# A change to a kernel

A Trainium2 kernel in raw Bass. Each change is traced through the code before it is run; then its result is given, and at the end why.

## The inputs

From the reference program:

~~~python
kernel_name = 'mk_adaln_d1_jaxref_r8_271a69'
~~~

The reference program's inputs, by name, type and shape:

~~~text
L0_attn_y_all: float32 [1, 2048, 128]
L0_attn_Wq: float32 [128, 128]
L0_attn_bq: float32 [128]
L0_attn_Wk: float32 [128, 128]
L0_attn_bk: float32 [128]
L0_attn_Wv: float32 [128, 128]
L0_attn_bv: float32 [128]
L0_attn_Wo: float32 [128, 128]
L0_attn_bo: float32 [128]
L0_ffn_w_router: float32 [128, 16]
L0_ffn_b_router: float32 [16]
L0_ffn_w1: float32 [512, 128]
L0_ffn_b1: float32 [512]
L0_ffn_w2: float32 [128, 512]
L0_ffn_b2: float32 [128]
L0_c: float32 [1, 128]
L0_wmod: float32 [128, 768]
~~~

## The kernel

This version passes the check below. Parts that the changes do not touch are left out, as marked.

~~~python
from contextlib import ExitStack
import concourse.bass as bass
from concourse import mybir
ALU = mybir.AluOpType
ACT = mybir.ActivationFunctionType
AX = mybir.AxisListType
F32 = mybir.dt.float32
F32R = mybir.dt.float32r
BF16 = mybir.dt.bfloat16
P = 128
GT = 4
GW = GT * P
EPS = 1e-5
FAR = -1e30
FURTHEST = 3e38
WAKE = 32
Q = 32
RING = 6
SCORE_BANKS = 3
VECTOR_SPLITS = ()
SCALAR_NORMS = (2, 3, 4, 5, 6, 7)
VECTOR_HALVES = ()
HIDES_FROM = 1
ONE_TURNS = (1, 2, 3)
SWUNG = (0, 1, 2)
UNDER = -87.33
SCORED_AHEAD = (0, 1, 2, 4, 5, 6)
FIRST_MAXES = ("a0", "a1", "a2", "a3")
TENSOR_PLAN = """
z0 z10 z1 f0 f1 z2 z6 q0 z4 z3 a0 a1 a2 a3 n1 p1 z7 b0 p0 q1 s0 p2 z5 a4 a5 s1 s2 s3 a6 n2 a7 w0 a8 a9 w1 w2
w3 a10 a11 p4 z9 p6 z8 b1 q2 o0 s4 n3 a12 p5 a13 s5 s6 a14 s7 a15 a16 w4 s8 a17 s9 a18 w5 a19 q3 a20 s10 a21
w6 a22 s11 a23 w7 a24 w8 b2 w9 w10 a25 s12 a26 w11 s13 s14 a27 a28 s15 a29 s16 o1 s17 s18 a30 w12 a31 w13 s19
a32 w14 a33 s20 a34 s21 s22 a35 w15 a36 w16 a37 w17 a38 n4 w18 a39 w19 s23 w20 b3 r0 w21 s24 s25 s26 w22 w23
s27 s28 o2 m0 w24 s29 w25 s30 s31 n5 h0 w26 s32 w27 s33 r1 w28 s34 s35 w29 h1 s36 s37 z11 m1 w30 w31 n6 h2 h3
s38 w32 w33 s39 r2 d0 h4 w34 w35 w36 w37 w38 w39 h5 d1 o3 d2 d3 h6 m2 h7 d4 h8 d5 h9 d6 n7 h10 d7 r3 h11 d8
h12 d9 y0 m3 h13 y1 v12 v13 d10 d11 h14 v14 h15 v15 d12 y2 d13 d14 d15 t0 y3 t1
"""
SCALAR_PLAN = """
z0 z2 j0 z1 z3 j1 q0 z6 z4 z11 n1 a2 z9 q1 e0 z5 e1 e2 e3 n2 z13 c0 z12 a3 q2 z8 e4 n3 e5 e6 e7 e8 e9 q3 e10
e11 e12 e13 c1 e14 e15 e16 e17 e18 e19 z7 a4 e20 n4 e21 a5 e22 e23 e24 e25 c2 e26 e27 e28 m0 e29 e30 n5 e31
e32 h0 e33 e34 a6 z14 m1 e35 h1 e36 n6 h2 e37 e38 e39 h3 c3 h4 h5 y0 m2 h6 h7 a7 h8 n7 y1 h9 h10 h11 m3 h12
h13 y2 h14 h15 y3 z15
"""
VECTOR_PLAN = """
j0 j1 z1 a0 a1 z2 g1 u0 z3 u1 g2 v1 z10 s0 s1 s2 s3 q0 n1 b0 g3 q1 s4 z5 s5 s6 s7 s8 s9 s10 s11 n2 b1 x0 s12
s13 s14 q2 s15 s16 n3 s17 s18 i8 s19 i9 s20 s21 i10 s22 s23 s24 i11 b2 s25 s26 g4 s27 s28 s29 x1 z6 s30 g5 s31
s32 s33 s34 s35 s36 i20 i21 q3 s37 s38 n4 s39 i22 i23 b3 m0 c0 x2 h0 n5 g6 m1 c1 i36 i37 h1 h2 n6 h3 i38 m2
i39 c2 h4 h5 x3 g7 h6 h7 h8 h9 n7 h10 m3 c3 h11 k12 k13 f0 f1 k14 k15 f2 f3 t0 t1
"""
GPSIMD_PLAN = """
z0 z1 z7 z8 j0 j1 p1 p2 z6 u0 l0 l1 l2 p3 z13 z4 u1 l4 l5 z10 l6 l7 l8 l9 l10 z11 u2 l12 l13 l14 l15 l16 l17
p4 l18 p5 l19 l20 l21 z9 l22 u3 l24 l25 l26 l27 l28 l29 l30 l31 l32 p6 k0 l33 l34 k1 l35 k2 l36 l37 l38 k3 k4
k5 p7 k6 k7 k8 k9 z12 k10 k11
"""
def adaln_attention_sparse_ffn(nc, x_in, wq_in, bq_in, wk_in, bk_in, wv_in, bv_in, wo_in, bo_in,
                               wr_in, br_in, w1_in, b1_in, w2_in, b2_in, c_in, wmod_in, out):
    _, T, D = x_in.shape
    HID = w1_in.shape[0]
    NBLK = wr_in.shape[1]
    TOPK = NBLK // 4
    BLK = HID // NBLK
    NT = T // P
    NG = T // GW
    NH = HID // P
    PADS = 8 - TOPK
    KEYS = NBLK + PADS
    PER = P // NBLK
    QSCALE = float(D) ** -0.5
    assert D == P and wq_in.shape[1] == P and HID == GW and NG == 4
    chunk_of = [(g, r, c) for g in range(NG) for r in range(GT) for c in range(g + 1)]
    def chunk_no(g, r, c):
        return sum(GT * (k + 1) for k in range(g)) + r * (g + 1) + c
    def chunk_width(g, r, c):
        return GW if c < g else P * (r + 1)
    tile_of = [(g, j) for g in range(NG) for j in range(GT * (g + 1))]
    def tile_no(g, j):
        return sum(GT * (k + 1) for k in range(g)) + j
    from_col = [P * max(0, j - GT * g) for g, j in tile_of]
    TILES = len(tile_of)
    def whole(t):
        return from_col[t] == GW - P
    def vector_splits(t):
        return t in VECTOR_SPLITS
    def splits_to(t, by_vector):
        return sum(vector_splits(k) == by_vector and not whole(k) for k in range(t + 1))
    def scalar_applies(n):
        return n in SCALAR_NORMS
    turn_of, turns = {}, 0
    for word in TENSOR_PLAN.split():
        if word[0] in "aboh" and word not in FIRST_MAXES:
            turn_of[word] = turns
            turns += 2 if word[0] == "o" else 1
    def result_part(g):
        return slice(0, GW if g < NG - 1 else GW // 2)
    def run(plan, steps):
        for word in plan.split():
            steps[word[0]](int(word[1:]))
    with ExitStack() as ctx:
        def sb(name, shape, dt=F32):
            return ctx.enter_context(nc.sbuf_tensor(name, shape, dt))
        def sem(name):
            return ctx.enter_context(nc.semaphore(name))
        bank = [ctx.enter_context(nc.psum_tensor(f"bank{i}", [P, GW], F32)) for i in range(8)]
        score_bank = bank[0:3]
        turn_bank = bank[3:5]
        ctx_bank, norm_bank, proj_bank = bank[5], bank[6], bank[7]
# ... lines 107 to 109 left out
        z_hi, z_lo = sb("z_hi", [P, NT, D], F32R), sb("z_lo", [P, NT, D], F32R)
        zt_hi, zt_lo = sb("zt_hi", [P, T], F32R), sb("zt_lo", [P, T], F32R)
        g_hi, g_lo = sb("g_hi", [P, T], F32R), sb("g_lo", [P, T], F32R)
# ... lines 113 to 134 left out
        w1 = sb("w1", [P, NH, P])
        w1_t = sb("w1_t", [P, HID])
        w2, w2_gated = sb("w2", [P, HID]), sb("w2_gated", [P, HID])
# ... lines 138 to 146 left out
        BQ, BK = range(2)
        silu = sb("silu", [P, 3])
        mod, one_cb = sb("mod", [P, 6]), sb("one_cb", [P, 1])
        SA, CA, GA, GB, SB_, CB = range(6)
        MOD_TILE = (0, 1, 2, 5, 3, 4)
# ... lines 152 to 158 left out
        filler = sb("filler", [P, P], BF16)
# ... lines 160 to 165 left out
        cmax = sb("cmax", [P, NT, NG])
        nmax = sb("nmax", [P, NG, 2 * P])
# ... lines 168 to 193 left out
            sem(n) for n in ("wqk_mm", "wqk_t_s", "fold_mm", "fold_hi_s", "fold_lo_s"))
        wv_mm, wv_t_s, back_mm, ga_row_s, back_s, back_bias_s = (
            sem(n) for n in ("wv_mm", "wv_t_s", "back_mm", "ga_row_s", "back_s", "back_bias_s"))
        w1_turned, w1_t_s, w1_mm, w1_full_s, w1_bias_s, w1_hi_s, w1_lo_s = (
            sem(n) for n in ("w1_turned", "w1_t_s", "w1_mm", "w1_full_s", "w1_bias_s", "w1_hi_s", "w1_lo_s"))
        w2_turned, w2_hi_s, w2_lo_s, wr_mm, wr_full_s, wr_s = (
            sem(n) for n in ("w2_turned", "w2_hi_s", "w2_lo_s", "wr_mm", "wr_full_s", "wr_s"))
        stats, power_s = sem("stats"), sem("power_s")
        xn_by_act, xn_by_dve = sem("xn_by_act"), sem("xn_by_dve")
        nmax_s, score_hid = sem("nmax_s"), sem("score_hid")
        dve_step, pool_step = sem("dve_step"), sem("pool_step")
        xt_mm, nt_hi_s, nt_lo_s, z_tok_s = sem("xt_mm"), sem("nt_hi_s"), sem("nt_lo_s"), sem("z_tok_s")
        q_mm, q_hi_s, q_lo_s = sem("q_mm"), sem("q_hi_s"), sem("q_lo_s")
        turn_mm, turn_out, first_max_mm, first_max = (sem(n) for n in ("turn_mm", "turn_out", "first_max_mm", "first_max"))
        scored, p_hi_s, p_full_s, p_bank_s = sem("scored"), sem("p_hi_s"), sem("p_full_s"), sem("p_bank_s")
        p_lo_pool, p_lo_dve, pv_done = sem("p_lo_pool"), sem("p_lo_dve"), sem("pv_done")
        ctx_out = sem("ctx_out")
        logits_mm, keys_s, chosen_s, chosen_turned, keep_s = (
            sem(n) for n in ("logits_mm", "keys_s", "chosen_s", "chosen_turned", "keep_s"))
        hid_hi_s, hid_lo_dve, hid_lo_pool = (sem(n) for n in ("hid_hi_s", "hid_lo_dve", "hid_lo_pool"))
        y_mm, y_out, y_turned, res_s = (sem(n) for n in ("y_mm", "y_out", "y_turned", "res_s"))
# ... lines 215 to 218 left out
        row = lambda v: v.rearrange("(o n) -> o n", o=1)
        def grp(a, g):
            return a[:, g * GW:(g + 1) * GW]
        def tile(a, n):
            return a[:, n * P:(n + 1) * P]
        def dealt(a):
            return a.rearrange("p (q m) -> p m q", m=NH)
        def tokens(a, g):
            return a[:, g * GT:(g + 1) * GT, :]
        def norm_rows(n):
            return xn1[:, n] if n < NG else xn2[:, n % 2]
        def norm_half(n, first, second):
            return grp(first if n < NG else second, n % NG)
        def norm_applied(n):
            if n == 0:
                return first_applied, GT
            by_act = scalar_applies(n)
            return xn_by_act if by_act else xn_by_dve, sum(scalar_applies(k) == by_act for k in range(1, n + 1))
        def one_turn(g):
            return g in ONE_TURNS
        def masked_by_tensor(g):
            return g < 1
        def vector_halves(n):
            return n in VECTOR_HALVES or n // NH in shut_by_tensor
        def hid_lo_done(n):
            by_vector = vector_halves(n)
            return hid_lo_dve if by_vector else hid_lo_pool, sum(vector_halves(k) == by_vector for k in range(n + 1))
        def hides(t):
            g, j = tile_of[t]
            return g >= HIDES_FROM and j >= GT * g
        def hidden_to(t):
            return sum(hides(k) for k in range(t + 1))
        def score_free(t):
            if whole(t):
                return p_hi_s, t + 1
            by_vector = vector_splits(t)
            return p_lo_dve if by_vector else p_full_s, splits_to(t, by_vector)
        def split_done(t):
            by_vector = vector_splits(t)
            return p_lo_dve if by_vector else p_lo_pool, splits_to(t, by_vector)
        def turned_bank(word, k=0):
            return turn_bank[(turn_of[word] + k) % 2]
        def filled(word, k=0):
            return turn_mm, turn_of[word] + k + 1
        def emptied(word, k=0):
            return turn_out, turn_of[word] + k + 1
        def first_max_bank(k):
            return (score_bank[2], score_bank[1], turn_bank[0], turn_bank[1])[k]
        value_cols = norm_bank[:, 0:P]
        back_cols, gate_cols = (norm_bank[:, k * P:(k + 1) * P] for k in (0, 1))
        up_bank, down_bank, router_cols = ctx_bank, ctx_bank, ctx_bank[:, 0:NBLK]
        def first_bank(i):
            return (norm_bank, turn_bank[1])[i]
        def y_bank(n):
            return (proj_bank, proj_bank, score_bank[1], proj_bank)[n]
        def result_bank(n):
            return (ctx_bank, score_bank[2], ctx_bank, score_bank[2])[n]
        def row_bank(i):
            return (norm_bank, score_bank[0])[i]
        def highest(g):
            return sums_bank(g)[:, GW // 2 + GT * NBLK:GW // 2 + GT * NBLK + GT]
        def sums_bank(g):
            return norm_bank if g < NG - 1 else score_bank[0]
        def store_row(queue, i):
            t = GT // 2 + i
            queue.wait_ge(row_res_s, i + 1)
            queue.dma_start(out_tiles[NG - 1][:, t:t + 1, :],
                            res[:, (NG - 1) % 2, t * P:(t + 1) * P].rearrange("p (i d) -> p i d", d=D)).then_inc(stored[NG - 1], 16)
        block = ctx.enter_context(nc.Block())
        @block.sync
        def _(sp):
            def load(dst, src, done):
                sp.dma_start(dst, src).then_inc(done, 16)
            def load_column(n, src, done):
                load(cols[:, n:n + 1], src.rearrange("(p o) -> p o", o=1), done)
            def load_x(g):
                load(tokens(x, g), x_tiles[g], x_in_s[g])
            def load_bias(n, src, done):
                load(bias_pad[0:1, n, :], row(src), done)
            for i in range(2):
                load(x[:, 2 * i:2 * i + 2, :], x_tiles[0][:, 2 * i:2 * i + 2, :], x_in_s[0] if i else x_first_s)
            load(wk[:], wk_in, wk_in_s)
            sp.wait_ge(pads_made, 1)
            load_bias(BQ, bq_in, bias_qk_in_s)
            load_bias(BK, bk_in, bias_qk_in_s)
            load_x(1)
            load(wmod[:, 2 * D:], wmod_in[:, 2 * D:], mod2_in_s)
            load(w1[:], w1_in.rearrange("(p m) d -> p m d", p=P), w1_in_s)
            load(wv[:], wv_in, wv_in_s)
            load_x(2)
            load(w2[:], w2_in, w2_in_s)
            load(wo[:], wo_in, wo_in_s)
            load_column(BV, bv_in, bv_in_s)
            load(bo_row[:], row(bo_in), bo_in_s)
            load_column(B2, b2_in, b2_in_s)
            load_x(3)
            load(b1_row[:], row(b1_in), b1_in_s)
            load(wr[:], wr_in, wr_in_s)
            load(br_row[:], row(br_in), wr_in_s)
            for n in range(NG):
                g, part = n, result_part(n)
                sp.wait_ge(res_s, n + 1)
                sp.dma_start(out_tiles[g][:, part.start // P:part.stop // P, :],
                             res[:, g % 2, part].rearrange("p (i d) -> p i d", d=D)).then_inc(stored[g], 16)
            store_row(sp, 1)
            for g in range(NG):
                sp.wait_ge(stored[g], 16 if g < NG - 1 else 48)
        @block.gpsimd
        def _(pool):
            steps = [0]
            def ahead(ins):
                steps[0] += 1
                ins.then_inc(pool_step, 1)
            def step(ins):
                ahead(ins)
                pool.wait_ge(pool_step, steps[0])
            def power(n):
                k, g = n // NG, n % NG
                t = slice(g * GT, g * GT + GT)
                pool.wait_ge(stats, n + 1)
                if scalar_applies(n):
                    ahead(pool.tensor_scalar(neg_mean[:, k, t], mv[:, k, t, 0], -1.0, None, ALU.mult))
                step(pool.tensor_scalar(rstd[:, k, t], mv[:, k, t, 1], EPS, None, ALU.add))
                last = pool.tensor_tensor(rstd[:, k, t], rstd[:, k, t], pow_half[:], ALU.pow)
                if scalar_applies(n):
                    step(last)
                    last = pool.tensor_tensor(mean_rstd[:, k, t], neg_mean[:, k, t], rstd[:, k, t], ALU.mult)
                last.then_inc(power_s, 1)
            def first_half_power(i):
                t = slice(2 * i, 2 * i + 2)
                pool.wait_ge(stats if i else first_stats, 1)
                step(pool.tensor_scalar(rstd[:, 0, t], mv[:, 0, t, 1], EPS, None, ALU.add))
                pool.tensor_tensor(rstd[:, 0, t], rstd[:, 0, t], pow_half[:, 0:2], ALU.pow).then_inc(power_s if i else first_power, 1)
            def token_halves(g):
                pool.wait_ge(*norm_applied(g))
                step(pool.tensor_copy(tokens(z_hi, g), norm_rows(g)))
                pool.tensor_tensor(tokens(z_lo, g), norm_rows(g), tokens(z_hi, g).bitcast(F32),
                                   ALU.subtract).then_inc(z_tok_s, 1)
            def gates():
                both = slice(GA, GB + 1)
                step(pool.tensor_scalar(half_sign[:], mod[:, both], 0.0, 0.5, ALU.is_ge, ALU.subtract))
                step(pool.tensor_tensor(gate[:, both], mod[:, both], half_sign[:], ALU.mult))
                step(pool.tensor_scalar(gate[:, both], gate[:, both], 4.0, 0.5, ALU.mult, ALU.max))
                step(pool.tensor_tensor(gate[:, both], gate[:, both], half_sign[:], ALU.mult))
                pool.tensor_scalar(ga_wide[:], ident[:], 0.0, gate[:, GA:GA + 1], ALU.mult, ALU.add).then_inc(gate_s, 1)
                pool.wait_ge(b2_in_s, 16)
                step(pool.tensor_scalar(gbb2[:], gate[:, GB:GB + 1], cols[:, B2:B2 + 1], None, ALU.mult))
                pool.tensor_scalar(gbb2_wide[:], ident[:], 0.0, gbb2[:], ALU.mult, ALU.add).then_inc(gate_s, 1)
            def prepare(i):
                if i == 0:
                    pool.memset(pow_half[:], -0.5)
# ... lines 370 to 422 left out
            def split(t):
                s, w, n = t % RING, from_col[t], splits_to(t, False)
                pool.wait_ge(p_full_s, n)
                pool.tensor_tensor(p_lo[:, s, w:], p_full[:, n % 2, w:], p_hi[:, s, w:].bitcast(F32),
                                   ALU.subtract).then_inc(p_lo_pool, 1)
            def hidden_low(n):
                m = n % NH
                pool.wait_ge(hid_hi_s, n + 1)
                pool.tensor_tensor(hid_lo[:, m, :], hid_full[:, n % 2, :], hid_hi[:, m, :].bitcast(F32),
                                   ALU.subtract).then_inc(hid_lo_pool, 1)
            run(GPSIMD_PLAN, {"z": prepare, "j": first_half_power, "p": power, "u": token_halves, "l": split, "k": hidden_low})
        @block.scalar
        def _(act):
# ... lines 436 to 440 left out
            def prepare(i):
# ... lines 442 to 491 left out
                elif i == 8:
                    act.wait_ge(w2_turned, 1)
                    nc.scalar.copy(w2_full[:], down_bank[:])
                    nc.scalar.copy(w2t_hi[:], down_bank[:]).then_inc(w2_hi_s, 1)
            def apply(n):
                k = n // NG
                act.wait_ge(power_s, n + 1)
                if n == 0 or n == NG:
                    act.wait_ge(ones_made, n // NG + 1)
                elif n >= NG + 2:
                    act.wait_ge(xt_mm, n - 1)
                for i in range(GT):
                    t = n % NG * GT + i
                    last = nc.scalar.activation(norm_rows(n)[:, i, 1:], x[:, t, 1:], ACT.Identity,
                                                bias=mean_rstd[:, k, t:t + 1], scale=rstd[:, k, t:t + 1])
                last.then_inc(xn_by_act, 1)
            def first_high(i):
                half = slice(i * GW // 2, (i + 1) * GW // 2)
                act.wait_ge(xt_mm if i else first_turned, 1)
                nc.scalar.copy(zt_hi[:, half], first_bank(i)[:, 0:GW // 2]).then_inc(nt_hi_s if i else first_hi, 1)
            def norm_high(n):
                act.wait_ge(xt_mm, n + 1)
                nc.scalar.copy(norm_half(n, zt_hi, h_hi), norm_bank[:]).then_inc(nt_hi_s, 1)
            def q_high(g):
                act.wait_ge(q_mm, g + 1)
                nc.scalar.copy(grp(g_hi, g), proj_bank[:]).then_inc(q_hi_s, 1)
            def exps(t):
                s, w = t % RING, from_col[t]
                src = score_bank[t % SCORE_BANKS][:, w:]
                if hides(t):
                    act.wait_ge(score_hid, hidden_to(t))
                else:
                    act.wait_ge(scored, t + 1)
                if t >= RING:
                    act.wait_ge(pv_done, t - RING + 1)
                if whole(t):
                    nc.scalar.activation(p_last[:], src, ACT.Exp).then_inc(p_hi_s, 1)
                    return
                nc.scalar.activation(p_hi[:, s, w:], src, ACT.Exp).then_inc(p_hi_s, 1)
                if vector_splits(t):
                    nc.scalar.activation(src, src, ACT.Exp).then_inc(p_bank_s, 1)
                else:
                    n = splits_to(t, False)
                    if n > 2:
                        act.wait_ge(p_lo_pool, n - 2)
                    nc.scalar.activation(p_full[:, n % 2, w:], src, ACT.Exp).then_inc(p_full_s, 1)
            def ctx_copy(g):
                act.wait_ge(pv_done, tile_no(g + 1, 0))
                if g >= 1:
                    act.wait_ge(*filled(f"o{g - 1}", 1))
                nc.scalar.copy(ctx_sb[:], ctx_bank[:]).then_inc(ctx_out, 1)
            def keep_copy(g):
                act.wait_ge(chosen_turned, g + 1)
                if g in shut_by_tensor:
                    nc.scalar.copy(shut[:], norm_bank[:, 0:GW // 2].bitcast(BF16)).then_inc(keep_s, 1)
                else:
                    keeps, chose = grp(keep, g), norm_bank[:, 0:GW // 2].bitcast(BF16)
                    if g in SWUNG:
                        keeps = keeps.rearrange("c (i b t) -> c b i t", i=GT, b=GT)
                        chose = chose.rearrange("c (b i t) -> c b i t", i=GT, b=GT)
                    nc.scalar.copy(keeps, chose).then_inc(keep_s, 1)
            def hidden(n):
                by_tensor = n // NH in shut_by_tensor
                act.wait_ge(*(filled if by_tensor else emptied)(f"h{n}"))
                if n >= NH:
                    act.wait_ge(y_mm, n - NH + 1)
                if by_tensor:
                    half = GW // 2
                    nc.scalar.activation(hid_hi[:, n % NH, 0:half], turned_bank(f"h{n}")[:, 0:half], ACT.Relu).then_inc(hid_hi_s, 1)
                    nc.scalar.activation(hid_last[:, n % NH, :], turned_bank(f"h{n}")[:, half:], ACT.Relu).then_inc(hid_last_s, 1)
                    return
                nc.scalar.copy(hid_hi[:, n % NH, :], hid_full[:, n % 2, :]).then_inc(hid_hi_s, 1)
            def y_copy(n):
                g, part = n, result_part(n)
                act.wait_ge(y_mm, NH * (n + 1))
                if n == 0:
                    act.wait_ge(gate_s, 2)
                elif n >= 2:
                    act.wait_ge(y_turned, g - 1)
                nc.scalar.activation(y_sb[:, g % 2, part], y_bank(n)[:, part], ACT.Identity, bias=gbb2[:]).then_inc(y_out, 1)
            run(SCALAR_PLAN, {"z": prepare, "j": first_high, "a": apply, "n": norm_high, "q": q_high, "e": exps, "c": ctx_copy,
                              "m": keep_copy, "h": hidden, "y": y_copy})
        @block.vector
        def _(dve):
            steps = [0]
            def step(ins):
                steps[0] += 1
                ins.then_inc(dve_step, 1)
                dve.wait_ge(dve_step, steps[0])
            def norm_stats(n):
# ... lines 582 to 585 left out
                else:
                    dve.wait_ge(*emptied(f"o{g}", 1))
                for i in range(GT):
                    last = nc.vector.bn_stats(st[:, k, g * GT + i, :], x[:, g * GT + i, :])
# ... lines 590 to 593 left out
            def first_stat(i):
                dve.wait_ge(x_in_s[0] if i else x_first_s, 16)
                for t in (2 * i, 2 * i + 1):
                    last = nc.vector.bn_stats(st[:, 0, t, :], x[:, t, :])
                step(last)
                for t in (2 * i, 2 * i + 1):
                    last = nc.vector.bn_aggr(mv[:, 0, t, :], st[:, 0, t, :])
                last.then_inc(stats if i else first_stats, 1)
            def first_apply(i):
                dve.wait_ge(power_s if i else first_power, 1)
                if i == 0:
                    dve.wait_ge(ones_made, 1)
                for t in (2 * i, 2 * i + 1):
                    nc.vector.tensor_scalar(norm_rows(0)[:, t, 1:], x[:, t, 1:], mv[:, 0, t, 0:1],
                                            rstd[:, 0, t:t + 1], ALU.subtract, ALU.mult).then_inc(first_applied, 1)
            def apply(n):
                dve.wait_ge(power_s, n + 1)
                for i in range(GT):
                    t = n * GT + i
                    last = nc.vector.tensor_scalar(norm_rows(n)[:, i, 1:], x[:, t, 1:], mv[:, 0, t, 0:1],
                                                   rstd[:, 0, t:t + 1], ALU.subtract, ALU.mult)
                last.then_inc(xn_by_dve, 1)
            def first_low(i):
                half = slice(i * GW // 2, (i + 1) * GW // 2)
                dve.wait_ge(nt_hi_s if i else first_hi, 1)
                last = nc.vector.tensor_tensor(zt_lo[:, half], first_bank(i)[:, 0:GW // 2], zt_hi[:, half].bitcast(F32),
                                               ALU.subtract)
                if i:
                    last.then_inc(nt_lo_s, 1)
            def norm_low(n):
                dve.wait_ge(nt_hi_s, n + 1)
                nc.vector.tensor_tensor(norm_half(n, zt_lo, h_lo), norm_bank[:],
                                        norm_half(n, zt_hi, h_hi).bitcast(F32), ALU.subtract).then_inc(nt_lo_s, 1)
            def q_low(g):
                dve.wait_ge(q_hi_s, g + 1)
                nc.vector.tensor_tensor(grp(g_lo, g), proj_bank[:], grp(g_hi, g).bitcast(F32),
                                        ALU.subtract).then_inc(q_lo_s, 1)
            def row_max(k):
                g, r, c = chunk_of[k]
                n, w = g * GT + r, chunk_width(g, r, c)
                top = nmax[:, g, Q * r:Q * r + 1]
                if g == 0:
                    dve.wait_ge(first_max_mm, r + 1)
                    if r == 0:
                        dve.wait_ge(ones_made, 2)
                    nc.vector.tensor_reduce(top, first_max_bank(r)[:, 0:w], AX.X, ALU.max, negate=True).then_inc(first_max, 1)
                    return
                src = turned_bank(f"a{k}")[:, 0:w]
                dve.wait_ge(*filled(f"a{k}"))
                if c < g:
                    nc.vector.tensor_reduce(cmax[:, n, c:c + 1], src, AX.X, ALU.max, negate=True).then_inc(turn_out, 1)
                    return
                if masked_by_tensor(g):
                    last = nc.vector.tensor_reduce(cmax[:, n, c:c + 1], src, AX.X, ALU.max, negate=True)
                else:
                    dve.wait_ge(future_made, 1)
                    last = nc.vector.tensor_tensor_reduce(out=src, in0=src, in1=future[:, GW - w:], scale=-1.0, scalar=FURTHEST,
                                                          op0=ALU.add, op1=ALU.min, accum_out=cmax[:, n, c:c + 1])
                last.then_inc(turn_out, 1)
                dve.wait_ge(*emptied(f"a{k}"))
                nc.vector.tensor_reduce(top, cmax[:, n, 0:g + 1], AX.X, ALU.min).then_inc(nmax_s, 1)
            def shift(g):
                dve.wait_ge(*filled(f"b{g}"))
                dve.wait_ge(q_lo_s, g + 1)
                src = turned_bank(f"b{g}")
                if one_turn(g):
                    for r in range(GT):
                        last = nc.vector.tensor_copy(tile(g_lo, g * GT + r)[0:1, :], src[Q * r:Q * r + 1, 0:P])
                else:
                    last = nc.vector.tensor_copy(grp(g_lo, g)[0:1, :], src[0:1, :])
                last.then_inc(turn_out, 1)
            def hide(t):
                w = from_col[t]
                later = score_bank[t % SCORE_BANKS][:, w:w + P]
                dve.wait_ge(scored, t + 1)
                if hidden_to(t) == 1:
                    dve.wait_ge(unseen_made, 1)
                nc.vector.tensor_tensor(later, later, unseen[:], ALU.add).then_inc(score_hid, 1)
            def split(t):
                s, w = t % RING, from_col[t]
                dve.wait_ge(p_bank_s, splits_to(t, True))
                nc.vector.tensor_tensor(p_lo[:, s, w:], score_bank[t % SCORE_BANKS][:, w:], p_hi[:, s, w:].bitcast(F32),
                                        ALU.subtract).then_inc(p_lo_dve, 1)
            def attention_out(g):
                for half in range(2):
                    src = turned_bank(f"o{g}", half)[:].rearrange("p (i d) -> p i d", i=2)
                    t = g * GT + 2 * half
                    dve.wait_ge(*filled(f"o{g}", half))
                    step(nc.vector.reciprocal(rden[:, t:t + 2], src[:, :, P]))
                    for i in range(2):
                        last = nc.vector.scalar_tensor_tensor(out=x[:, t + i, :], in0=src[:, i, 0:P],
                                                              scalar=rden[:, t + i:t + i + 1], in1=x[:, t + i, :],
                                                              op0=ALU.mult, op1=ALU.add)
                    last.then_inc(turn_out, 1)
# ... lines 688 to 722 left out
            def hidden(n):
                g = n // NH
                dve.wait_ge(*filled(f"h{n}"))
                if n % NH == 0:
                    dve.wait_ge(keep_s, g + 1)
                if n >= 2:
                    dve.wait_ge(*hid_lo_done(n - 2))
                nc.vector.scalar_tensor_tensor(out=hid_full[:, n % 2, :], in0=turned_bank(f"h{n}")[:], scalar=0.0,
                                               in1=grp(keep, g), op0=ALU.max, op1=ALU.mult).then_inc(turn_out, 1)
            def hidden_low(n):
                m = n % NH
                dve.wait_ge(hid_hi_s, n + 1)
                if n // NH in shut_by_tensor:
                    part = result_part(NG - 1)
                    dve.wait_ge(hid_last_s, n % NH + 1)
                    nc.vector.scalar_tensor_tensor(out=hid_lo[:, m, part], in0=turned_bank(f"h{n}")[:, part], scalar=0.0,
                                                   in1=hid_hi[:, m, part].bitcast(F32), op0=ALU.max,
                                                   op1=ALU.subtract).then_inc(hid_lo_dve, 1)
                    return
                nc.vector.tensor_tensor(hid_lo[:, m, :], hid_full[:, n % 2, :], hid_hi[:, m, :].bitcast(F32),
                                        ALU.subtract).then_inc(hid_lo_dve, 1)
            def finish(n):
                g, part = n, result_part(n)
                if g >= 2:
                    dve.wait_ge(stored[g - 2], 16)
                dve.wait_ge(y_turned, n + 1)
                nc.vector.tensor_tensor(res[:, g % 2, part], result_bank(n)[:, part],
                                        tokens(x, g).rearrange("p i d -> p (i d)")[:, part], ALU.add).then_inc(res_s, 1)
# ... lines 751 to 776 left out
            def row_finish(i):
                t = GT // 2 + i
                if i == 0:
                    dve.wait_ge(x_due_s, 1)
                    dve.wait_ge(stored[NG - 3], 16)
                dve.wait_ge(row_mm, i + 1)
                nc.vector.tensor_tensor(res[:, (NG - 1) % 2, t * P:(t + 1) * P], row_bank(i)[:, 0:P], x_due[:, i, :],
                                        ALU.add).then_inc(row_res_s, 1)
# ... lines 785 to 795 left out
            nc.vector.memset(nmax[:, 0, :], 0.0)
            nc.vector.memset(nmax[:, 1:, 0:P], 0.0).then_inc(ones_made, 1)
            run(VECTOR_PLAN, {"z": prepare, "j": first_stat, "a": first_apply, "v": apply, "u": first_low, "g": norm_stats, "n": norm_low, "q": q_low, "s": row_max, "b": shift,
                              "i": hide, "l": split, "x": attention_out, "m": logits, "c": choose, "h": hidden, "k": hidden_low, "f": finish, "t": row_finish})
        @block.tensor
        def _(pe):
            mm = nc.tensor.matmul
            def three(dst, w_hi, w_lo, m_hi, m_lo, hi_wait=None, lo_wait=None, start=True, stop=True):
                if hi_wait:
                    pe.wait_ge(*hi_wait)
                mm(dst, w_hi, m_hi, start=start, stop=False)
                mm(dst, w_lo, m_hi, start=False, stop=False)
                if lo_wait:
                    pe.wait_ge(*lo_wait)
                return mm(dst, w_hi, m_lo, start=False, stop=stop)
            def turn_free(word, k=0):
                n = turn_of[word] + k
                if n >= 2:
                    pe.wait_ge(turn_out, n - 1)
                else:
                    pe.wait_ge(first_max, 3 + n)
            def turn_norm(n):
                pe.wait_ge(*norm_applied(n))
                if n < NG:
                    pe.wait_ge(nt_lo_s, n)
                    if n == 1:
                        pe.wait_ge(wv_t_s, 1)
                    elif n == 2:
                        pe.wait_ge(back_s, 1)
                elif n == NG:
                    pe.wait_ge(nt_lo_s, NG)
                    pe.wait_ge(ones_made, 2)
                elif n > NG:
                    pe.wait_ge(keep_s, n - NG)
                for i in range(GT):
                    last = nc.tensor.transpose(tile(norm_bank, i), norm_rows(n)[:, i, :], ident[:])
                last.then_inc(xt_mm, 1)
            def turn_first(half):
                if half == 0:
                    pe.wait_ge(ident_made, 1)
                    pe.wait_ge(ones_made, 1)
                for i in range(2):
                    pe.wait_ge(first_applied, 2 * half + i + 1)
                    last = nc.tensor.transpose(tile(first_bank(half), i), norm_rows(0)[:, 2 * half + i, :], ident[:])
                last.then_inc(xt_mm if half else first_turned, 1)
            def project_q(g):
                if g == 0:
# ... lines 843 to 851 left out
                three(proj_bank[:], fold_hi[:], fold_lo[:], grp(zt_hi, g), grp(zt_lo, g),
                      (nt_hi_s, g + 1), (nt_lo_s, g + 1)).then_inc(q_mm, 1)
            def find_max(k):
                g, r, c = chunk_of[k]
# ... lines 856 to 868 left out
                        pe.wait_ge(copies_made, 1)
                    last = mm(dst[:, w - P:w], ident_b[:], causal[:], start=False, stop=True)
                last.then_inc(turn_mm if g > 0 else first_max_mm, 1)
            def turn_max(g):
                dst = turned_bank(f"b{g}")
                turn_free(f"b{g}")
                if g == 0:
                    pe.wait_ge(first_max, GT)
                else:
                    pe.wait_ge(nmax_s, GT * g)
                if one_turn(g):
                    last = nc.tensor.transpose(tile(dst, 0), nmax[:, g, 0:P], ident[:])
                else:
                    for r in range(GT):
                        last = nc.tensor.transpose(tile(dst, r), nmax[:, g, Q * r:Q * r + P], ident[:])
                last.then_inc(turn_mm, 1)
            def first_passes(t):
                g, j = tile_of[t]
                w = from_col[t]
# ... lines 888 to 896 left out
                if j == 0:
                    pe.wait_ge(q_hi_s, g + 1)
                    pe.wait_ge(nt_lo_s, g + 1)
                high = g_hi[:, g * GW + w:(g + 1) * GW]
                mm(dst[:, w:], tile(zt_hi, j), high, start=True, stop=False)
# ... lines 902 to 933 left out
            def project_out(g):
                pe.wait_ge(ctx_out, g + 1)
                if g == 0:
                    pe.wait_ge(back_bias_s, 1)
                    pe.wait_ge(ones_made, 2)
                for half in range(2):
                    dst = turned_bank(f"o{g}", half)
                    turn_free(f"o{g}", half)
                    for i in range(2):
                        last = mm(dst[:, 2 * i * P:2 * i * P + P + 1], tile(ctx_sb, 2 * half + i), back[:],
                                  start=True, stop=True)
                    last.then_inc(turn_mm, 1)
# ... lines 946 to 996 left out
            def shut_channels(n):
                pe.wait_ge(keep_s, n // NH + 1)
                mm(turned_bank(f"h{n}")[:], spread[:], shut[:], start=False, stop=True).then_inc(turn_mm, 1)
            def down_rows(i):
                t = i * P
                for m in range(NH):
                    pe.wait_ge(hid_last_s, m + 1)
                    last = mm(row_bank(i)[:, 0:P], hid_last[:, m, t:t + P], tile(w2_full, m), start=(m == 0), stop=(m == NH - 1))
                last.then_inc(row_mm, 1)
# ... lines 1006 to 1020 left out
            def turn_y(n):
                g, part = n, result_part(n)
                if n == 0:
                    pe.wait_ge(ctx_out, NG)
                elif n == 1:
                    pe.wait_ge(*score_free(TILES - 2))
                elif n < NG:
                    pe.wait_ge(res_s, n - 1)
                pe.wait_ge(y_out, n + 1)
                for i in range(part.start // P, part.stop // P):
                    last = nc.tensor.transpose(tile(result_bank(n), i), tile(y_sb[:, g % 2], i), ident[:])
                last.then_inc(y_turned, 1)
            def prepare(i):
# ... lines 1034 to 1076 left out
                elif i == 7:
                    pe.wait_ge(w1_t_s, 1)
                    pe.wait_ge(lift_s, 3)
                    mm(up_bank[:], lift2[:], w1_t[:], start=True, stop=True).then_inc(w1_mm, 1)
                elif i == 8:
                    pe.wait_ge(w2_gated_s, 1)
# ... lines 1083 to 1086 left out
                elif i == 11:
                    pe.wait_ge(gate_s, 2)
                    pe.wait_ge(q_lo_s, NG)
                    nc.tensor.transpose(proj_bank[:, 0:P], gbb2_wide[:], ident[:]).then_inc(gbb2_mm, 1)
                elif i == 9:
                    pe.wait_ge(wr_in_s, 32)
                    pe.wait_ge(lift_s, 3)
                    pe.wait_ge(ctx_out, 1)
                    mm(router_cols, lift2[:], wr[:], start=True, stop=True).then_inc(wr_mm, 1)
            def wake(i):
                for _ in range(2):
                    mm(ctx_bank[:, 0:P], filler[:], filler[:], start=True, stop=True)
            pe.wait_ge(filler_made, 1)
            for _ in range(WAKE):
                mm(ctx_bank[:, 0:P], filler[:], filler[:], start=True, stop=True)
            run(TENSOR_PLAN, {"i": wake, "z": prepare, "f": turn_first, "n": turn_norm, "q": project_q, "a": find_max, "b": turn_max,
                              "p": first_passes, "s": score, "w": weigh, "o": project_out, "r": router, "m": turn_choice, "h": hidden,
                              "v": shut_channels, "d": down, "t": down_rows, "y": turn_y})
_INS = ['L0_attn_y_all', 'L0_attn_Wq', 'L0_attn_bq', 'L0_attn_Wk', 'L0_attn_bk', 'L0_attn_Wv', 'L0_attn_bv',
        'L0_attn_Wo', 'L0_attn_bo', 'L0_ffn_w_router', 'L0_ffn_b_router', 'L0_ffn_w1', 'L0_ffn_b1', 'L0_ffn_w2',
        'L0_ffn_b2', 'L0_c', 'L0_wmod']
_OUTS = [((1, 2048, 128), 'float32')]
def kernel(**inputs):
# ... lines 1110 to 1115 left out
    for name in _INS:
        a = _np.ascontiguousarray(inputs[name])
        arrays[f"in_{name}_dram"] = a
        args.append(nc.dram_tensor(f"in_{name}_dram", a.shape, _mybir.dt.from_np(a.dtype), kind="ExternalInput").ap())
    for i, (shape, dtype) in enumerate(_OUTS):
        dt = _mybir.dt.from_np(_np.dtype(dtype))
        args.append(nc.dram_tensor(f"out_{i}_dram", shape, dt, kind="ExternalOutput").ap())
# ... lines 1123 to 1127 left out
~~~

## The check

Each version is built for the chip and then run in the instruction-level simulator with its race detector on. The run must end, and the outputs must be finite and agree with the reference within bounds. A version can fail by a data race, a semaphore race, a deadlock, NaN or inf, wrong values, a read of memory that it has not written, or a refusal by the build. The simulator fills memory that was never written with NaN and refuses most reads of bytes that still belong to an earlier tile. The race detector takes semaphore waits and drains, with what follows from them, as order. Queue order serves between TensorE's matmuls and transposes, except in the row-tile case below; on another engine it does not order a compute instruction's write after an earlier compute instruction's read, whatever the distance. It also counts as data races, when nothing orders them, two engines on one PSUM bank and 32-partition quadrant, reads included; two matmuls from different row tiles of one tiling mode into one bank and quadrant; and two Pool instructions in which different Q7 cores both read or both write the same 16 partitions, the cores being counted from each operand's start partition. A wait on an engine's compute instruction covers its earlier compute instructions. Most reads of SBUF or PSUM bytes last written under another tensor's name are refused, padding included.

## Change 1, to the kernel above

~~~diff
--- before.py
+++ after.py
@@ -18,39 +18,34 @@
 RING = 6
 SCORE_BANKS = 3
 VECTOR_SPLITS = ()
-SCALAR_NORMS = (2, 3, 4, 5, 6, 7)
+SCALAR_NORMS = (1, 2, 3, 4, 5, 6, 7)
 VECTOR_HALVES = ()
 HIDES_FROM = 1
 ONE_TURNS = (1, 2, 3)
 SWUNG = (0, 1, 2)
 UNDER = -87.33
+SHIFT_SCALAR = (0, 1, 2, 3)
 SCORED_AHEAD = (0, 1, 2, 4, 5, 6)
 FIRST_MAXES = ("a0", "a1", "a2", "a3")
 TENSOR_PLAN = """
-z0 z10 z1 f0 f1 z2 z6 q0 z4 z3 a0 a1 a2 a3 n1 p1 z7 b0 p0 q1 s0 p2 z5 a4 a5 s1 s2 s3 a6 n2 a7 w0 a8 a9 w1 w2
-w3 a10 a11 p4 z9 p6 z8 b1 q2 o0 s4 n3 a12 p5 a13 s5 s6 a14 s7 a15 a16 w4 s8 a17 s9 a18 w5 a19 q3 a20 s10 a21
-w6 a22 s11 a23 w7 a24 w8 b2 w9 w10 a25 s12 a26 w11 s13 s14 a27 a28 s15 a29 s16 o1 s17 s18 a30 w12 a31 w13 s19
-a32 w14 a33 s20 a34 s21 s22 a35 w15 a36 w16 a37 w17 a38 n4 w18 a39 w19 s23 w20 b3 r0 w21 s24 s25 s26 w22 w23
-s27 s28 o2 m0 w24 s29 w25 s30 s31 n5 h0 w26 s32 w27 s33 r1 w28 s34 s35 w29 h1 s36 s37 z11 m1 w30 w31 n6 h2 h3
-s38 w32 w33 s39 r2 d0 h4 w34 w35 w36 w37 w38 w39 h5 d1 o3 d2 d3 h6 m2 h7 d4 h8 d5 h9 d6 n7 h10 d7 r3 h11 d8
-h12 d9 y0 m3 h13 y1 v12 v13 d10 d11 h14 v14 h15 v15 d12 y2 d13 d14 d15 t0 y3 t1
+z0 i0 i1 z10 i2 i3 i4 i5 z1 i6 i7 f0 i8 f1 i9 z2 z6 q0 z3 z4 z7 a0 a1 a2 a3 n1 p2 p1 p0 b0 q1 s0 s1 a4 a5 z5 s2 a6 s3 a7 n2 w0 a8 a9
+w1 w2 w3 a10 a11 p4 z9 p6 z8 b1 q2 o0 n3 s4 a12 p5 a13 s5 s6 a14 s7 a15 a16 w4 s8 a17 w5 a18 s9 a19 q3 a20 s10
+a21 w6 a22 s11 a23 w7 a24 w8 b2 w9 a25 w10 s12 a26 s13 a27 s14 w11 s15 a28 a29 w12 s16 o1 s17 s18 s19 a30 a31
+s20 w13 s21 a32 w14 a33 s22 a34 w15 a35 s23 w16 a36 a37 w17 w18 a38 a39 n4 w19 w20 b3 w21 r0 w22 s24 s25 h0 z11
+s26 w23 s27 s28 m0 s29 w24 n5 o2 s30 s31 h1 s32 r1 w25 w26 w27 h2 s33 w28 s34 w29 m1 w30 h3 n6 s35 s36 s37 r2
+s38 w31 w32 w33 h4 w34 w35 w36 s39 m2 w37 w38 w39 h5 d0 o3 d1 d2 d3 h6 h7 d4 h8 d5 h9 d6 n7 d7 h10 r3 d8 h11 d9
+d10 m3 y0 h12 v12 h13 v13 y1 d11 h14 v14 h15 v15 d12 d13 y2 d14 d15 t0 y3 t1
 """
 SCALAR_PLAN = """
-z0 z2 j0 z1 z3 j1 q0 z6 z4 z11 n1 a2 z9 q1 e0 z5 e1 e2 e3 n2 z13 c0 z12 a3 q2 z8 e4 n3 e5 e6 e7 e8 e9 q3 e10
-e11 e12 e13 c1 e14 e15 e16 e17 e18 e19 z7 a4 e20 n4 e21 a5 e22 e23 e24 e25 c2 e26 e27 e28 m0 e29 e30 n5 e31
-e32 h0 e33 e34 a6 z14 m1 e35 h1 e36 n6 h2 e37 e38 e39 h3 c3 h4 h5 y0 m2 h6 h7 a7 h8 n7 y1 h9 h10 h11 m3 h12
-h13 y2 h14 h15 y3 z15
+z0 z2 j0 z1 j1 z3 q0 z6 z11 z4 a1 n1 u0 b0 z9 a2 q1 e0 z5 e1 e2 n2 u1 e3 c0 z13 z12 a3 z8 b1 q2 e4 n3 u2 e5 e6 e7 e8 q3 e9 e10 e11 b2 e12 e13 c1 u3 e14 e15 e16 z7 e17 e18 e19 e20 a4 e21 n4 e22 e23 b3 a5 e24 e25 e26 c2 m0 e27 e28 e29 n5 e30 h0 e31 e32 a6 h1 e33 m1 e34 n6 e35 e36 e37 z14 h2 h3 e38 e39 c3 h4 m2 h5 y0 h6 h7 a7 h8 n7 h9 y1 h10 m3 h11 h12 h13 y2 h14 h15 y3 z15
 """
 VECTOR_PLAN = """
-j0 j1 z1 a0 a1 z2 g1 u0 z3 u1 g2 v1 z10 s0 s1 s2 s3 q0 n1 b0 g3 q1 s4 z5 s5 s6 s7 s8 s9 s10 s11 n2 b1 x0 s12
-s13 s14 q2 s15 s16 n3 s17 s18 i8 s19 i9 s20 s21 i10 s22 s23 s24 i11 b2 s25 s26 g4 s27 s28 s29 x1 z6 s30 g5 s31
-s32 s33 s34 s35 s36 i20 i21 q3 s37 s38 n4 s39 i22 i23 b3 m0 c0 x2 h0 n5 g6 m1 c1 i36 i37 h1 h2 n6 h3 i38 m2
-i39 c2 h4 h5 x3 g7 h6 h7 h8 h9 n7 h10 m3 c3 h11 k12 k13 f0 f1 k14 k15 f2 f3 t0 t1
+j0 j1 z1 a0 z2 a1 u0 z3 u1 g1 z10 g2 s0 s1 s2 s3 q0 n1 g3 s4 s5 z5 s6 s7 q1 s8 s9 s10 s11 n2 x0 s12 s13 s14 q2 s15 s16 n3 s17 i8 s18 s19 i9 s20 s21 i10 s22 s23 s24 i11 s25 z6 s26 s27 q3 s28 s29 g4 x1 g5 s30 i20 s31 s32 s33 s34 s35 i21 s36 s37 i22 s38 s39 n4 i23 m0 c0 h0 x2 n5 g6 h1 m1 c1 n6 i36 h2 h3 i37 m2 i38 c2 i39 h4 h5 x3 g7 h6 h7 h8 h9 n7 h10 m3 c3 h11 f0 k12 k13 f1 k14 k15 f2 f3 t0 t1
 """
 GPSIMD_PLAN = """
-z0 z1 z7 z8 j0 j1 p1 p2 z6 u0 l0 l1 l2 p3 z13 z4 u1 l4 l5 z10 l6 l7 l8 l9 l10 z11 u2 l12 l13 l14 l15 l16 l17
-p4 l18 p5 l19 l20 l21 z9 l22 u3 l24 l25 l26 l27 l28 l29 l30 l31 l32 p6 k0 l33 l34 k1 l35 k2 l36 l37 l38 k3 k4
-k5 p7 k6 k7 k8 k9 z12 k10 k11
+z0 z1 j0 j1 z4 u0 p1 z7 p2 z6 z8 l0 l1 l2 z13 p3 u1 z11 u2 l4 l5 l6 l7 l8 l9 z10 l10 l12 l13 l14 l15 l16 l17 l18 p4
+l19 l20 l21 p5 l22 z9 u3 l24 l25 l26 l27 l28 l29 l30 p6 l31 k0 l32 l33 k1 l34 l35 l36 k2 l37 l38 k3 k4 k5 p7 k6
+k7 k8 k9 k10 k11 z12
 """
 def adaln_attention_sparse_ffn(nc, x_in, wq_in, bq_in, wk_in, bk_in, wv_in, bv_in, wo_in, bo_in,
                                wr_in, br_in, w1_in, b1_in, w2_in, b2_in, c_in, wmod_in, out):
@@ -85,11 +80,11 @@
         return sum(vector_splits(k) == by_vector and not whole(k) for k in range(t + 1))
     def scalar_applies(n):
         return n in SCALAR_NORMS
-    turn_of, turns = {}, 0
+    turn_of, turns = {}, []
     for word in TENSOR_PLAN.split():
         if word[0] in "aboh" and word not in FIRST_MAXES:
-            turn_of[word] = turns
-            turns += 2 if word[0] == "o" else 1
+            turn_of[word] = len(turns)
+            turns += [word] * (2 if word[0] == "o" else 1)
     def result_part(g):
         return slice(0, GW if g < NG - 1 else GW // 2)
     def run(plan, steps):
@@ -200,9 +195,9 @@
             sem(n) for n in ("w2_turned", "w2_hi_s", "w2_lo_s", "wr_mm", "wr_full_s", "wr_s"))
         stats, power_s = sem("stats"), sem("power_s")
         xn_by_act, xn_by_dve = sem("xn_by_act"), sem("xn_by_dve")
-        nmax_s, score_hid = sem("nmax_s"), sem("score_hid")
+        nmax_s, shift_s, score_hid = sem("nmax_s"), sem("shift_s"), sem("score_hid")
         dve_step, pool_step = sem("dve_step"), sem("pool_step")
-        xt_mm, nt_hi_s, nt_lo_s, z_tok_s = sem("xt_mm"), sem("nt_hi_s"), sem("nt_lo_s"), sem("z_tok_s")
+        xt_mm, nt_hi_s, nt_lo_s, z_hi_s, z_tok_s = (sem(n) for n in ("xt_mm", "nt_hi_s", "nt_lo_s", "z_hi_s", "z_tok_s"))
         q_mm, q_hi_s, q_lo_s = sem("q_mm"), sem("q_hi_s"), sem("q_lo_s")
         turn_mm, turn_out, first_max_mm, first_max = (sem(n) for n in ("turn_mm", "turn_out", "first_max_mm", "first_max"))
         scored, p_hi_s, p_full_s, p_bank_s = sem("scored"), sem("p_hi_s"), sem("p_full_s"), sem("p_bank_s")
@@ -260,8 +255,14 @@
             return turn_bank[(turn_of[word] + k) % 2]
         def filled(word, k=0):
             return turn_mm, turn_of[word] + k + 1
+        def shifted_by_scalar(word):
+            return word[0] == "b" and int(word[1:]) in SHIFT_SCALAR
+        def turn_emptied(n):
+            if shifted_by_scalar(turns[n]):
+                return shift_s, 1 + SHIFT_SCALAR.index(int(turns[n][1:]))
+            return turn_out, sum(not shifted_by_scalar(word) for word in turns[:n + 1])
         def emptied(word, k=0):
-            return turn_out, turn_of[word] + k + 1
+            return turn_emptied(turn_of[word] + k)
         def first_max_bank(k):
             return (score_bank[2], score_bank[1], turn_bank[0], turn_bank[1])[k]
         value_cols = norm_bank[:, 0:P]
@@ -350,8 +351,7 @@
                 step(pool.tensor_scalar(rstd[:, 0, t], mv[:, 0, t, 1], EPS, None, ALU.add))
                 pool.tensor_tensor(rstd[:, 0, t], rstd[:, 0, t], pow_half[:, 0:2], ALU.pow).then_inc(power_s if i else first_power, 1)
             def token_halves(g):
-                pool.wait_ge(*norm_applied(g))
-                step(pool.tensor_copy(tokens(z_hi, g), norm_rows(g)))
+                pool.wait_ge(z_hi_s, g + 1)
                 pool.tensor_tensor(tokens(z_lo, g), norm_rows(g), tokens(z_hi, g).bitcast(F32),
                                    ALU.subtract).then_inc(z_tok_s, 1)
             def gates():
@@ -515,6 +515,19 @@
             def q_high(g):
                 act.wait_ge(q_mm, g + 1)
                 nc.scalar.copy(grp(g_hi, g), proj_bank[:]).then_inc(q_hi_s, 1)
+            def shift(g):
+                act.wait_ge(*filled(f"b{g}"))
+                act.wait_ge(q_lo_s, g + 1)
+                src = turned_bank(f"b{g}")
+                if one_turn(g):
+                    for r in range(GT):
+                        last = nc.scalar.copy(tile(g_lo, g * GT + r)[0:1, :], src[Q * r:Q * r + 1, 0:P])
+                else:
+                    last = nc.scalar.copy(grp(g_lo, g)[0:1, :], src[0:1, :])
+                last.then_inc(shift_s, 1)
+            def token_high(g):
+                act.wait_ge(*norm_applied(g))
+                nc.scalar.copy(tokens(z_hi, g), norm_rows(g)).then_inc(z_hi_s, 1)
             def exps(t):
                 s, w = t % RING, from_col[t]
                 src = score_bank[t % SCORE_BANKS][:, w:]
@@ -569,7 +582,7 @@
                 elif n >= 2:
                     act.wait_ge(y_turned, g - 1)
                 nc.scalar.activation(y_sb[:, g % 2, part], y_bank(n)[:, part], ACT.Identity, bias=gbb2[:]).then_inc(y_out, 1)
-            run(SCALAR_PLAN, {"z": prepare, "j": first_high, "a": apply, "n": norm_high, "q": q_high, "e": exps, "c": ctx_copy,
+            run(SCALAR_PLAN, {"z": prepare, "j": first_high, "a": apply, "n": norm_high, "q": q_high, "b": shift, "u": token_high, "e": exps, "c": ctx_copy,
                               "m": keep_copy, "h": hidden, "y": y_copy})
         @block.vector
         def _(dve):
@@ -650,9 +663,12 @@
                     last = nc.vector.tensor_tensor_reduce(out=src, in0=src, in1=future[:, GW - w:], scale=-1.0, scalar=FURTHEST,
                                                           op0=ALU.add, op1=ALU.min, accum_out=cmax[:, n, c:c + 1])
                 last.then_inc(turn_out, 1)
-                dve.wait_ge(*emptied(f"a{k}"))
-                nc.vector.tensor_reduce(top, cmax[:, n, 0:g + 1], AX.X, ALU.min).then_inc(nmax_s, 1)
+                if r == GT - 1:
+                    dve.wait_ge(*emptied(f"a{k}"))
+                    tops = nmax[:, g, 0:P].rearrange("p (r o) -> p r o", r=GT)[:, :, 0]
+                    nc.vector.tensor_reduce(tops, tokens(cmax, g)[:, :, 0:g + 1], AX.X, ALU.min).then_inc(nmax_s, 1)
             def shift(g):
+                assert g not in SHIFT_SCALAR
                 dve.wait_ge(*filled(f"b{g}"))
                 dve.wait_ge(q_lo_s, g + 1)
                 src = turned_bank(f"b{g}")
@@ -811,7 +827,7 @@
             def turn_free(word, k=0):
                 n = turn_of[word] + k
                 if n >= 2:
-                    pe.wait_ge(turn_out, n - 1)
+                    pe.wait_ge(*turn_emptied(n - 2))
                 else:
                     pe.wait_ge(first_max, 3 + n)
             def turn_norm(n):
@@ -875,7 +891,7 @@
                 if g == 0:
                     pe.wait_ge(first_max, GT)
                 else:
-                    pe.wait_ge(nmax_s, GT * g)
+                    pe.wait_ge(nmax_s, g)
                 if one_turn(g):
                     last = nc.tensor.transpose(tile(dst, 0), nmax[:, g, 0:P], ident[:])
                 else:
@@ -1094,8 +1110,7 @@
                     pe.wait_ge(ctx_out, 1)
                     mm(router_cols, lift2[:], wr[:], start=True, stop=True).then_inc(wr_mm, 1)
             def wake(i):
-                for _ in range(2):
-                    mm(ctx_bank[:, 0:P], filler[:], filler[:], start=True, stop=True)
+                mm(ctx_bank[:, 0:P], filler[:], filler[:], start=True, stop=True)
             pe.wait_ge(filler_made, 1)
             for _ in range(WAKE):
                 mm(ctx_bank[:, 0:P], filler[:], filler[:], start=True, stop=True)
~~~

### Trace

1. The hunks, in the diff's order.
 - `SCALAR_NORMS` gains 1, so norm 1 moves from VectorE to ScalarE. This touches `mean_rstd`, `xn1[:,1]` and `xn_by_act`.
 - `SHIFT_SCALAR = (0,1,2,3)` is new.
 - All four plans are reordered: ScalarE gains `a1`, `u0..u3`, `b0..b3`; VectorE loses `v1` and `b0..b3`; Pool moves `u0` ahead of `p1`.
 - `turns` becomes a list of words, and `turn_emptied` splits `turn_out` from the new `shift_s`.
 - New semaphores are `shift_s` and `z_hi_s`.
 - Pool `token_halves` loses its `z_hi` copy and waits on `z_hi_s`.
 - ScalarE gains `shift` (writes row 0 of `g_lo`) and `token_high` (writes `z_hi`).
 - `row_max` reduces four rows at once into `nmax`, and `turn_max` waits `nmax_s >= g`.
 - `wake` issues one matmul to `ctx_bank`, and `i0..i9` enter the tensor plan.

2. Norm 1 on ScalarE. `scalar_applies(1)` is now true, so Pool `power(1)` also computes `neg_mean[:,0,4:8]` and `mean_rstd[:,0,4:8]`, and `last.then_inc(power_s, 1)` follows. ScalarE `apply(1)` starts with `act.wait_ge(power_s, n + 1)`, that is 2, and then reads `mean_rstd[:,0,4:8]`. The operands are SBUF scalars with a written producer. `norm_applied(1)` returns `(xn_by_act, 1)`, and `a1` is the first ScalarE apply, so norms 1, 2, 3 count 1, 2, 3. The data are sound. Any early write over the ones column's memset is ordered through `g1`, which follows VectorE `a0` and its `ones_made` wait. What remains is when `power_s` reaches 2.

3. Who raises `power_s`? In printed code, `first_half_power(1)` raises it to 1 (`power_s if i else first_power`), and `power(n)` raises it by 1. With `p1` first among the `p` words, `power_s` is 2 only after Pool runs `p1`. The wait `n + 1` for each n agrees with that count. Pool `prepare` is partly left out, but an increment there would put the counts of the passing code off by one.

4. Token halves. Pool `token_halves(0)` now begins `pool.wait_ge(z_hi_s, g + 1)`, that is 1. `z_hi_s` is created by this diff, and its only increment is in ScalarE's new `token_high`: `nc.scalar.copy(tokens(z_hi, g), norm_rows(g)).then_inc(z_hi_s, 1)`. So Pool `u0` cannot pass before ScalarE executes `u0`.

5. Does each engine's order let that happen? The ScalarE plan starts `z0 z2 j0 z1 j1 z3 q0 z6 z11 z4 a1 n1 u0 b0`. The Pool plan starts `z0 z1 j0 j1 z4 u0 p1 z7 p2`. By hand:
 - Pool runs `j0`, `j1` (`power_s` = 1), `z4`, then stops in `u0` on `z_hi_s >= 1`, which is 0.
 - ScalarE runs up to `a1`, then stops on `power_s >= 2`, which is 1.
 - ScalarE `u0` stands after `a1` and `n1` in the same stream, so `z_hi_s` stays 0.
 - Pool `p1` stands after `u0`, so `power_s` stays 1.
 
 Each waits on the other. A wait stands in its engine's own instruction stream, and the Trainium skill's overview of the architecture gives every engine its own sequencer and program counter, so no later step of that stream can overtake it. In the earlier version `token_halves(0)` waited only on `first_applied`, which VectorE raises.

6. Could something else release the ring? VectorE raises `stats` and `first_applied`, and TensorE raises `xt_mm`; neither raises `power_s` or `z_hi_s` in printed code. VectorE `g1` can raise `stats` to 2, which satisfies the wait inside `p1`, yet Pool never reaches `p1`. `n1` gives a second closure: it needs `xt_mm >= 2`, from TensorE `n1`, which needs `xn_by_act >= 1`, from the same blocked `a1`. The cycle holds on every schedule.

7. The turn counts. New order of turn words: `b0 a4 .. a11 b1 o0 a12 .. a24 b2 a25 .. a29 o1 a30 .. a39 b3 h0 o2 h1 .. h5 o3 h6 ..`. For `a5`, index 2, `turn_emptied(0)` gives `shift_s >= 1` for `b0`. For `a6`, index 3, the wait is on `a4`, `turn_out >= 1`. VectorE's order `s4..s11 x0 s12..s29 x1 s30..s39 h0 x2 h1..h5 x3 h6` matches the non-shift words, so counts agree at the middle (`o1` after `a29`) and at `o3`. TensorE `hidden` is partly left out; its own waits are not guessed at.

8. The merged maximum. For g=1 the only reduction comes at `k` = 11 (r=3, c=1). The wait on `emptied("a11")` covers VectorE's earlier `cmax` writes for rows 4 to 7. `tops` is columns 0, 32, 64, 96 of `nmax[:, 1, 0:P]`, the same columns as `Q * r`. The output is [128, 4] from [128, 4, 2]. One increment per group gives `nmax_s` = 1, 2, 3, matching `turn_max`.

9. The ScalarE shift. It waits on `q_lo_s >= g + 1`, so row 0 of `g_lo` is overwritten after VectorE's `q_low`. For `one_turn`, sources start at partitions 0, 32, 64, 96 of the turn bank and the destination is partition 0. Completion is on `shift_s`. Whether the unprinted part of TensorE `score` waits on `shift_s` cannot be read, since those lines are left out; the old wait may go through `emptied("b…")`, which the new helper redirects.

10. Wake matmuls write `ctx_bank[:, 0:P]` at `i0..i9`, all before `z2`. They use the same tiles as the opening `WAKE` loop and no other printed use of that bank precedes them. These add nothing to the outcome.

11. Weighing. Steps 4 to 6 give a closed ring near the start: Pool `u0` needs ScalarE `u0`, which sits behind ScalarE `a1`, which needs Pool `p1`, which sits behind Pool `u0`. It rests on printed plans and printed waits and does not depend on timing. The unread shift wait of step 9 would only matter later, in scores, which are not reached. The run is expected to stop with ScalarE on `power_s >= 2` and Pool on `z_hi_s >= 1`.

Verdict before the run: it deadlocks (chance of passing: 3 in 100).

### Result

The version deadlocked.

~~~text
DeadlockException: Deadlock detected!
simulate(): machine quiescent with 27 timeline(s) still parked — deadlock:
  core 0 I-119: parked on SemWait { wait: SyncWait { sync_type: semaphore, id: 183, ant_name: Some("z_hi_s"), wait_mode: sem_ge_imm, wait_value: Some(1), wait_reg: None }, receive_overhead_ns: 35 }
  core 0 I-1295: parked on SemWait { wait: SyncWait { sync_type: semaphore, id: 173, ant_name: Some("xn_by_act"), wait_mode: sem_ge_imm, wait_value: Some(1), wait_reg: None }, receive_overhead_ns: 12 }
  core 0 I-351: parked on SemWait { wait: SyncWait { sync_type: semaphore, id: 172, ant_name: Some("power_s"), wait_mode: sem_ge_imm, wait_value: Some(2), wait_reg: None }, receive_overhead_ns: 8 }
[cut]
~~~

## Trying a fix

Steps 4 to 6 found this ring. I-119 is Pool `u0` on `z_hi_s` 1, I-351 ScalarE `a1` on `power_s` 2, and I-1295 TensorE `n1` on `xn_by_act` 1. Running Pool `p1` before `u0` supplies the missing count and keeps every new producer.

~~~diff
--- before.py
+++ after.py
@@ -44,5 +44,5 @@
 """
 GPSIMD_PLAN = """
-z0 z1 j0 j1 z4 u0 p1 z7 p2 z6 z8 l0 l1 l2 z13 p3 u1 z11 u2 l4 l5 l6 l7 l8 l9 z10 l10 l12 l13 l14 l15 l16 l17 l18 p4
+z0 z1 j0 j1 z4 p1 u0 z7 p2 z6 z8 l0 l1 l2 z13 p3 u1 z11 u2 l4 l5 l6 l7 l8 l9 z10 l10 l12 l13 l14 l15 l16 l17 l18 p4
 l19 l20 l21 p5 l22 z9 u3 l24 l25 l26 l27 l28 l29 l30 p6 l31 k0 l32 l33 k1 l34 l35 l36 k2 l37 l38 k3 k4 k5 p7 k6
 k7 k8 k9 k10 k11 z12
~~~

TensorE at `n1` has passed `q0`, so `nt_lo_s` was 1 and VectorE had finished `u1`; `g1` follows and can raise `stats` to 2. Then `p1` releases `a1`, both `n1` steps and ScalarE `u0`, which frees Pool. No count changes. The remaining risk is a later fault hidden so far: the left-out waits of `score` on the new shift, or other reordered preparation. The printed later waits appear consistent. Chance of passing: 82 in 100.

The patched version passed the check.

The pass confirms that Pool `p1` ahead of `u0` opens the ring, and that no later fault fails this check; the patched version was not run on a chip. The patch cures the fault with one swap. It gives up Pool `u0` running before `p1`, so `u0` now also stands behind `stats` 2. Moving ScalarE `u0` ahead of `a1` would open the ring too, since `token_high(0)` needs only `first_applied` 4.

## Why change 1 failed

The deciding rule comes from the code plus the Trainium skill's overview: each engine has one instruction stream, and waits stand in it. Before the change two things protected these lines: Pool's plan had `p1` ahead of `u0`, and `token_halves(0)` waited on nothing that ScalarE raises. The skill's hang guide lists unsatisfiable waits as a cause, so a chip should hang too (not run).

The trace in hindsight. Step 5 decided it, with steps 3 and 4 naming the sole printed increments; they hold. Step 6 adds the TensorE wait on `xn_by_act` that the message also shows.

Recounted without change: turn indices 1 to 3 for `a4`, `a5`, `a6`; k = 11 as the last chunk of group 1; `nmax_s` reaching 1, 2, 3.

Step 3 rests partly on left-out `prepare` lines; the parked wait at 2 agrees with it. Step 2's remark on the ones column rests on a memset not printed. Step 9 left open whether `score` waits for the ScalarE shift. That code is the same in the patched version, which passed, so under this check the doubt is settled; on the chip it is not run.

To carry over. When one job is split so that a second engine produces a half for the first, follow each new wait through the plans of all engines it leads to: the producer's word must not stand behind a wait that, directly or through another engine, only a later word of the consumer's plan can meet.
